# A change to a kernel

A Trainium2 kernel in raw Bass. Each change is traced through the code before it is run; then its result is given, and at the end why.

## The inputs

From the reference program:

~~~python
kernel_name = 'mk_decoder_postln_d1_seqx_r4_3a990d'
~~~

The reference program's inputs, by name, type and shape:

~~~text
x: float32 [4, 512, 512]
fside_BxS2xS2_0: float32 [4, 512, 512]
ctx_1024: float32 [4, 512, 256]
L0_attn_Wq: float32 [2048, 512]
L0_attn_Wk: float32 [512, 512]
L0_attn_Wv: float32 [512, 512]
L0_attn_Wo: float32 [512, 2048]
L0_ffn_up_weight: float32 [2048, 512]
L0_ffn_down_weight: float32 [512, 2048]
L0_ffn_up_scale: float32 [2048]
L0_ffn_down_scale: float32 [512]
L0_ffn_output_scale: float32 [1]
~~~

## The kernel

This version passes the check below. Parts that the changes do not touch are left out, as marked.

~~~python
from contextlib import ExitStack
import numpy as np
import concourse.bass as bass
from concourse import mybir
F32 = mybir.dt.float32
F32R = mybir.dt.float32r
BF16 = mybir.dt.bfloat16
ALU = mybir.AluOpType
ACT = mybir.ActivationFunctionType
AX = mybir.AxisListType
P = 128
B, L, D = 4, 512, 512
HQ, HKV, HD = 32, 8, 64
G = HQ // HKV
HF = HD // 2
KT = D // P
QT = L // P
TT = B * QT
SCALE = HD ** -0.5
MASKED = -1e38
# ... lines 21 to 27 stand in the diff
    with nc.sbuf_tensor("y", [P, TT, D], F32) as y, nc.sbuf_tensor("ident", [P, P], F32) as ident:
        build_attention(nc, x, x_t, wq_t, wkv_t, wo_t, cos_t, sin_t, y, ident)
        build_rest(nc, y, ident, fside, fside_t, ctx, ctx_t, up_t, down_t, up_s, down_s, out_s, out)
# ... lines 31 to 38 left out
def center(dve, link, yb, mv, std, inv):
    link(dve.reciprocal(inv, std))
    for t in range(QT):
        i = dve.tensor_scalar(yb[:, t, :], yb[:, t, :], mv[:, t, 0:1], inv[:, t:t + 1], ALU.subtract, ALU.mult)
    return i
def build_attention(nc, x, x_t, wq_t, wkv_t, wo_t, cos_t, sin_t, y, ident):
    with ExitStack() as es:
        def sb(name, shape, dt=F32):
            return es.enter_context(nc.sbuf_tensor(name, shape, dt))
        def pb(name, shape, dt=F32):
            return es.enter_context(nc.psum_tensor(name, shape, dt))
        def sem(name):
# ... lines 51 to 58 stand in the diff
        wkvT_hi = sb("wkvT_hi", [P, KT, P], F32R)
        wkvT_lo = sb("wkvT_lo", [P, KT, P], F32R)
        woT_hi = sb("woT_hi", [P, 2, D], F32R)
        woT_lo = sb("woT_lo", [P, 2, D], F32R)
        q_st = sb("q_st", [P, G, L], F32R)
        k_st = sb("k_st", [P, 2, 2, L], F32R)
        v_st = sb("v_st", [P, 2, KT, 3 * HD], F32R)
        cos_sb = sb("cos_sb", [P, L])
        sin_sb = sb("sin_sb", [P, L])
        mask = sb("mask", [P, L])
        q_tmp = sb("q_tmp", [P, 4, L])
        k_tmp = sb("k_tmp", [P, 2, L])
        probs = sb("probs", [P, 2, SCORES])
        pT_hi = sb("pT_hi", [P, PT_BLOCKS, P], F32R)
        pT_lo = sb("pT_lo", [P, PT_BLOCKS, P], F32R)
        o_part = sb("o_part", [P, L])
        o_sum = sb("o_sum", [P, L])
        o_hi = sb("o_hi", [P, 2, 2, L], F32R)
        o_lo = sb("o_lo", [P, 2, 2, L], F32R)
# ... lines 78 to 81 left out
        ln_stats = sb("ln_stats", [P, 2, QT, 6])
        ln_mv = sb("ln_mv", [P, 2, QT, 2])
# ... lines 84 to 90 stand in the diff
        x_in = [sem(f"x_in{b}") for b in range(B)]
        const_in = sem("const_in")
        raw_in = sem("raw_in")
        zeroed = sem("zeroed")
        consts = sem("consts")
        x_hi = sem("x_hi")
        x_lo = sem("x_lo")
        m0_full = sem("m0_full")
        m0_read = sem("m0_read")
        m1_full = sem("m1_full")
        m1_read = sem("m1_read")
        w_hi = sem("w_hi")
        w_lo = sem("w_lo")
# ... lines 104 to 119 left out
        exped = sem("exped")
        max_gate = sem("max_gate")
        v_gate = sem("v_gate")
        p_t = sem("p_t")
        p_hi = sem("p_hi")
        p_lo = sem("p_lo")
        pv = sem("pv")
# ... lines 127 to 129 left out
        r_repd = sem("r_repd")
# ... lines 131 to 134 left out
        o_his = sem("o_his")
        o_los = sem("o_los")
        def wait(eng, s, v):
# ... lines 138 to 148 stand in the diff
            return g * sum(len(w) for w in M0_ORDER) + (len(M0_BEFORE) + place(M0_ORDER, b, what))
        def m1_fill(g, b, what):
            if isinstance(g, int) and g == 0 and b == 0:
                assert what == "recip0"
                return 1
            return g * sum(len(w) for w in M1_ORDER) + (place(M1_ORDER, b, what) - (len(M1_ORDER[0]) - 1))
# ... lines 155 to 168 stand in the diff
            j = int(what[1]) if what != "kv" else 0
            if what[0] == "q":
                return [2, 0][j], *(t[:, 2 * j:2 * j + 2, :, :].rearrange("p k e c -> p (k e c)") for t in (wqT_hi, wqT_lo))
            if what == "kv":
                return 1, *(t[:, :, :].rearrange("p k c -> p (k c)") for t in (wkvT_hi, wkvT_lo))
# ... lines 174 to 182 stand in the diff
                for t in range([4, 1, 1, 1, 1][j]):
                    x_part(at)
# ... lines 185 to 212 stand in the diff
                sp.dma_start(y[:, b * QT:(b + 1) * QT, :], x_t[b].rearrange("p (k l) -> p k l", k=KT)).then_inc(x_in[b], 16)
            def load_x(b):
                sp.wait_ge(x_lo, KT * (b + 1))
                sp.dma_start(y[:, b * QT:(b + 1) * QT, :], x_v[b, :, :, :]).then_inc(x_in[b], 16)
            def move_k(u, buf):
                wait(sp, k_lo, u + 1)
                sp.dma_start(f32(k_st[HD:P, buf, 0, :]), f32(k_st[0:HD, buf, 0, :])).then_inc(k_dup, 16)
                sp.dma_start(f32(k_st[HD:P, buf, 1, :]), f32(k_st[0:HD, buf, 1, :])).then_inc(k_dup, 16)
            def move_q(u):
                for k, t in enumerate((1, 3, 0, 2)):
                    if k < 2:
                        sp.wait_ge(q_hi, u * 2 + (k + 1))
                    else:
                        sp.wait_ge(q_lo, u * 2 + (k - 1))
                    for h in range(G - 1):
                        wait(sp, scored, u * (4 * G) - (4 * G - 4 * h - 4))
                        sp.dma_start(f32(q_st[HF * k:HF * (k + 1), h, :]),
                                     q_tmp[HF * h:HF * (h + 1), t, :]).then_inc(q_moved, 16)
                for h in (G - 1,):
                    wait(sp, scored, u * (4 * G))
                    for k, t in enumerate((1, 3, 0, 2)):
                        sp.dma_start(f32(q_st[HF * k:HF * (k + 1), h, :]),
                                     q_tmp[HF * h:HF * (h + 1), t, :]).then_inc(q_moved_last, 16)
# ... lines 236 to 263 stand in the diff
            pool.wait_ge(zeroed, 1)
            pool.affine_select(out=ident[:, :], in_=ident[:, :], compare_op=ALU.not_equal, fill=1.0,
                               base=0, pattern=[[-1, P]], channel_multiplier=1).then_inc(consts, 1)
            pool.memset(mask[:, :], 0.0).then_inc(zeroed, 1)
            pool.memset(f32(pT_hi[:, 0, :]), 0.0).then_inc(consts, 1)
            pool.memset(f32(pT_lo[:, 0, :]), 0.0).then_inc(consts, 1)
            pool.wait_ge(zeroed, 2)
            pool.affine_select(out=mask[:, L - P:L], in_=mask[:, L - P:L], compare_op=ALU.is_ge, fill=MASKED,
# ... lines 272 to 275 left out
            def low_k(u, buf):
                pool.wait_ge(k_hi, u + 1)
                pool.tensor_tensor(k_st[0:HD, buf, 1, :], k_tmp[0:HD, 0, :], f32(k_st[0:HD, buf, 0, :]),
                                   ALU.subtract).then_inc(k_lo, 1)
            def rotate_q(u):
                pool.wait_ge(q_prod, (u + 1) * 4)
                pool.tensor_tensor(q_tmp[:, 0, :], q_tmp[:, 0, :], q_tmp[:, 1, :], ALU.subtract).then_inc(q_rot_even, 1)
                pool.tensor_tensor(q_tmp[:, 2, :], q_tmp[:, 2, :], q_tmp[:, 3, :], ALU.add).then_inc(q_rot_odd, 1)
            def low_q(u):
                for k in range(2):
                    pool.wait_ge(q_hi, u * 2 + (k + 1))
                    pool.tensor_tensor(q_tmp[:, 2 * k, :].bitcast(F32R), q_tmp[:, 2 * k, :], q_tmp[:, 2 * k + 1, :],
                                       ALU.subtract).then_inc(q_lo, 1)
            def low_weights(g, what):
                pool.wait_ge(w_hi, w_count(g, what))
                slot, hi, lo = weight_tiles(what)
                pool.tensor_tensor(lo, raw[:, slot, :], f32(hi), ALU.subtract).then_inc(w_lo, 1)
            def low_o(u, p, buf):
                pool.wait_ge(o_his, u * 2 + (p + 1))
                pool.tensor_tensor(o_lo[:, buf, p, :], o_sum[:, :], f32(o_hi[:, buf, p, :]),
                                   ALU.subtract).then_inc(o_los, 1)
            for what in ("q0", "q1", "kv"):
                low_weights(0, what)
            rotate_q(0)
            low_q(0)
# ... lines 301 to 339 stand in the diff
                act.wait_ge(m0_full, fill)
                act.activation(k_tmp[HD:P, 0, :], m0[HD:P, :], ACT.Copy).then_inc(v_copied, 1)
            def high_k(u, buf):
                act.wait_ge(k_rot, u + 1)
                wait(act, scored, (u - 1) * (4 * G))
                act.activation(k_st[0:HD, buf, 0, :], k_tmp[0:HD, 0, :], ACT.Copy).then_inc(k_hi, 1)
            def high_q(u, ks):
                for k in ks:
                    act.wait_ge((q_rot_even, q_rot_odd)[k], u + 1)
                    act.activation(q_tmp[:, 2 * k + 1, :].bitcast(F32R), q_tmp[:, 2 * k, :], ACT.Copy).then_inc(q_hi, 1)
            def high_v(fill, u, buf):
                act.wait_ge(m0_full, fill)
                wait(act, pv, (u - 1) * G)
                src = m0[:, 0:KT * HD].rearrange("p (k d) -> p k d", k=KT)
                act.activation(v_st[:, buf, :, 0:HD], src, ACT.Copy).then_inc(v_hi, 1)
                act.activation(v_st[:, buf, :, 2 * HD:3 * HD], src, ACT.Copy).then_inc(v_hi, 1)
            def exp(n, h, i):
                act.wait_ge(maxed, n * 4 + (i + 1))
                wait(act, r_done, n - 1)
# ... lines 359 to 364 stand in the diff
                a, c = (0, HD) if h % 2 == 0 else (HD, 0)
# ... lines 366 to 378 stand in the diff
                elif what == "kv":
                    copy_v(fill)
                elif what == "vT":
                    high_k(0, 0)
                    high_v(fill, 0, 0)
            for what in ("q0", "q1", "kv"):
                high_weights(0, what)
            prologue(x_part, step)
# ... lines 387 to 412 stand in the diff
                            x_part(t)
# ... lines 414 to 419 stand in the diff
                            exp(n + 1, (h + 1) % 2, 2)
                            exp(n + 1, (h + 1) % 2, 3)
                        if h == 0:
                            if nxt and prev:
                                high_k(u + 1, (b + 1) % 2)
                            if prev:
                                high_o(*before(g, b), 1)
                        if h == 1 and nxt:
                            high_v(m0_fill(g, b, "vT"), u + 1, (b + 1) % 2)
                        if h == 2:
# ... lines 430 to 438 stand in the diff
        def _(dve):
            def rope_k(u):
                dve.wait_ge(v_copied, u + 1)
                wait(dve, k_lo, u)
# ... lines 443 to 447 left out
                dve.sem_inc(m0_read, 1)
            def rope_q(fill, u, what):
                dve.wait_ge(m0_full, fill)
                if what == "even":
                    wait(dve, q_moved, u * (16 * 4 * (G - 1)))
                    wait(dve, q_moved_last, u * (16 * 4))
# ... lines 454 to 460 left out
                dve.sem_inc(m0_read, 1)
            def low_v(u, buf):
                dve.wait_ge(v_hi, (u + 1) * 2)
                dve.tensor_tensor(v_st[:, buf, :, HD:2 * HD], m0[:, 0:KT * HD].rearrange("p (k d) -> p k d", k=KT),
                                  f32(v_st[:, buf, :, 0:HD]), ALU.subtract).then_inc(m0_read, 1)
            def softmax_max(n, h, i):
                dve.wait_ge(scored, n * 4 + (i + 1))
                wait(dve, p_t, (n - 1) * 3)
                dve.sem_inc(max_gate, 1)
                dve.tensor_tensor_reduce(out=probs[:, h % 2, SO[i]:SO[i] + SW[i]], in0=ps_s[:, i % 2, 0:SW[i]],
                                         in1=mask[:, L - SW[i]:L], scale=-SCALE, scalar=3e38, op0=ALU.add,
                                         op1=ALU.min, accum_out=neg_max[:, h % 2, i:i + 1]).then_inc(maxed, 1)
            def add_o(n, h, q):
                dve.wait_ge(o_copied, n + 1)
                wait(dve, o_los, q)
# ... lines 476 to 490 stand in the diff
                links[0] += 1
# ... lines 492 to 504 stand in the diff
                elif what == "vT":
# ... lines 506 to 510 left out
            dve.wait_ge(consts, 4)
# ... lines 512 to 533 stand in the diff
                                softmax_max(n + 1, (h + 1) % 2, 1)
                            if k == 0 and (prev or h > 0):
                                add_o(n - 1, (h - 1) % G, u * 2 + (h - 1) // 2)
                        for t in x_later(g, b, h):
                            x_part(t)
# ... lines 539 to 550 stand in the diff
                        dve.reciprocal(r_inv[:, :, h // 2, h % 2], row_sum[:, h % 2, :]).then_inc(r_done, 1)
                        if h == 0:
                            if prev:
                                normalize(*before(g, b), 1)
                            if nxt:
                                rope_q(m0_fill(g, b, "odd"), u + 1, "odd")
                        if h == 1 and nxt:
                            low_v(u + 1, (b + 1) % 2)
                        if h == 2:
                            normalize(g, b, 0)
                            if nxt2:
                                rope_k(u + 2)
                        if h == 3:
# ... lines 564 to 570 stand in the diff
                            if p == 1:
                                dve.wait_ge(m1_full, recip_fill(g, b, 0))
                            elif prev:
# ... lines 574 to 587 stand in the diff
            for i in range(QT):
# ... lines 589 to 592 left out
        def _(pe):
            def product(dst, terms):
                for j, (a, c) in enumerate(terms):
# ... lines 596 to 599 left out
            def project(fill, b_next, what):
                pe.wait_ge(m0_read, fill - 1)
                if what == "vT":
                    pe.sem_inc(v_gate, 1)
                    for t in range(KT):
                        i = pe.transpose(m0[:, HD * t:HD * (t + 1)], k_tmp[HD:P, 0, P * t:P * (t + 1)],
                                         ident[HD:P, HD:P])
                    i.then_inc(m0_full, 1)
                    return
                terms = []
                for k in range(KT):
                    if what == "kv":
                        a = (wkvT_hi[:, k, :], wkvT_lo[:, k, :])
                    else:
                        e = {"even": 0, "odd": 1}[what]
                        a = (wqT_hi[:, k, e, :], wqT_lo[:, k, e, :])
                    terms += split_terms(*a, xT_hi[:, b_next, k, :], xT_lo[:, b_next, k, :])
                product(m0[:, :], terms).then_inc(m0_full, 1)
            def scores(n, u, h, buf, i):
                if h == 0 and i == 0:
                    pe.wait_ge(k_dup, (u + 1) * 32)
                    pe.wait_ge(q_moved, (u + 1) * (16 * 4 * (G - 1)))
                if h == G - 1 and i == 0:
                    pe.wait_ge(q_moved_last, (u + 1) * (16 * 4))
                wait(pe, maxed, n * 4 + (i - 1))
# ... lines 625 to 638 stand in the diff
                steps = [(0, slice(1, 5), 0, 1), (1, slice(5, 8), P, 2), (3, slice(0, 9, 8), 2 * P, 2), (2, slice(9, 11), 2 * P, 3)]
                for j, (kt, blocks, q0, need) in enumerate(steps):
                    pe.wait_ge(p_lo, n * 3 + need)
                    for s, pT in enumerate((pT_hi, pT_lo)):
                        i = pe.matmul(ps_o[:, q0:L], v_st[:, buf, kt, v0:v0 + P], pT[:, blocks, :],
                                      start=(j == 0 and s == 0), stop=(j == 3 and s == 1))
                i.then_inc(pv, 1)
# ... lines 646 to 652 stand in the diff
            def project_out(idx, u, buf, i, bank=m1[:, :]):
                if idx is not None:
                    pe.wait_ge(m1_read, idx - 1)
                pe.wait_ge(o_los, (u + 1) * 2)
                d = slice(P * i, P * (i + 1))
                terms = []
                for p in range(2):
                    terms += split_terms(o_hi[:, buf, p, d], o_lo[:, buf, p, d], woT_hi[:, p, :], woT_lo[:, p, :])
                product(bank, terms).then_inc(m1_full if idx is not None else tail_full, 1)
            pe.wait_ge(w_lo, w_count(0, "q1"))
            for j, what in enumerate(M0_BEFORE[:-1]):
                u = 1 if j == 4 else 0
                if what == "kv" and u == 0:
                    pe.wait_ge(w_lo, w_count(0, "kv"))
                if what == "vT":
                    pe.wait_ge(consts, 1)
                pe.wait_ge(x_lo, KT * (u + 1))
                project(j + 1, u, what)
            pe.wait_ge(consts, 4)
# ... lines 672 to 690 stand in the diff
                        if h == 0 and b != 1 and prev:
# ... lines 692 to 731 stand in the diff
I = D // 2
HT = 4 * D // P
# ... lines 734 to 776 left out
PIECES = 8
PIECE = HT * D * 2 // PIECES
def stages(chain, eng):
    return [s for _, e, c, s in PLAN if c == chain and e == eng and s[-1] != "+"]
def build_rest(nc, y, ident, fside, fside_t, ctx, ctx_t, up_t, down_t, up_s, down_s, out_s, out):
    with ExitStack() as es:
        def sb(name, shape, dt=F32):
            return es.enter_context(nc.sbuf_tensor(name, shape, dt))
        def pb(name, shape, dt=F32):
            return es.enter_context(nc.psum_tensor(name, shape, dt))
        def sem(name):
            return es.enter_context(nc.semaphore(name))
        def f32(ap):
            return ap.bitcast(F32)
        with nc.sbuf_tensor("stage", [P, PIECES // 2, PIECE], F32) as stage:
            pass
        x2T_hi = sb("x2T_hi", [P, 2, KT, L], F32R)
# ... lines 794 to 867 left out
        def wait(eng, s, v):
            if v > 0:
                eng.wait_ge(s, v)
        def x2_bank(t):
            return [p_b[:, :], pa[:, 0, :], pa[:, 1, :], p_b[:, :]][t]
        def after(eng, chain, e, b, stage_name):
            own = stages(chain, e)
            eng.wait_ge(done[chain + e], b * len(own) + own.index(stage_name) + 1)
        def ends(i, chain, e):
            i.then_inc(done[chain + e], 1)
        def run(eng, feed, a=None, b=None, f=None, n=None, s=None):
# ... lines 879 to 901 left out
        def _(sp):
            def piece(k):
                src = up_t if k < PIECES // 2 else down_t
                j = k % (PIECES // 2)
                sp.dma_start(stage[:, j, :], src[:, PIECE * j:PIECE * (j + 1)]).then_inc(piece_in[j], 16)
# ... lines 907 to 911 left out
            sp.dma_start(down_row[:, :], down_s.rearrange("(a d) -> a d", a=1).to_broadcast([P, D])).then_inc(small_in, 16)
# ... lines 913 to 951 left out
        def _(pool):
            pool.tensor_copy(ident8[:, :], ident[:, :]).then_inc(id_ready, 1)
            pool.memset(round_col[:, :], ROUND).then_inc(round_set, 1)
            def feed(p, j):
                n, _ = tile_of(p, j)
                if n is not None:
                    pool.wait_ge(hid_his, n + 1)
                    pool.tensor_tensor(hid_lo[:, n % 2, :], hid[:, n % 2, :], f32(hid_hi[:, n % 2, :]),
                                       ALU.subtract).then_inc(hid_los, 1)
# ... lines 961 to 973 left out
                    ends(pool.tensor_tensor(w_dn[:, t0 + 1, :], w_dn[:, t0 + 1, :], cm_b[:, :], ALU.mult), "B", "pool")
# ... lines 975 to 978 left out
                    ends(pool.tensor_tensor(y[:, n, :], y[:, n, :], pr[:, t % 2, :], ALU.add), "B", "pool")
# ... lines 980 to 986 left out
        def _(pe):
# ... lines 988 to 1068 left out
            def feed(p, j):
                n, m = tile_of(p, j)
                if n is not None:
# ... lines 1072 to 1076 left out
                    wait(pe, relued, n)
# ... lines 1078 to 1082 left out
                if m is not None:
                    b, h = divmod(m, HT)
                    pe.wait_ge(hid_los, m + 1)
                    for t in range(QT):
                        if h == 0:
                            wait(pe, dn_read, (b - 1) * QT + t + 1)
# ... lines 1089 to 1095 left out
        def _(act):
# ... lines 1097 to 1108 left out
            def a(b, name):
# ... lines 1110 to 1115 left out
                elif name[:6] == "xround":
                    after(act, "A", "dve", b, "xs")
                    wait(act, round_set, 1)
# ... lines 1119 to 1174 left out
            def feed(p, j):
                n, _ = tile_of(p, j)
                if n is not None:
# ... lines 1178 to 1180 left out
                    wait(act, hid_los, n - 1)
# ... lines 1182 to 1184 left out
                    act.activation(hid_hi[:, n % 2, :], hid[:, n % 2, :], ACT.Copy).then_inc(hid_his, 1)
            run("act", feed, a, b_, f, n_, signs)
        @block.vector
        def _(dve):
# ... lines 1189 to 1305 left out
            def f(b, name):
# ... lines 1307 to 1326 left out
                else:
                    dve.wait_ge(f_std, b + 1)
                    link(dve.reciprocal(norm_f[:, 1, :], norm_f[:, 0, :]))
                    for t in range(QT):
                        n = b * QT + t
                        dve.tensor_scalar(y[:, n, :], y[:, n, :], mv_f[:, t, 0:1], norm_f[:, 1, t:t + 1],
                                          ALU.subtract, ALU.mult).then_inc(f_done, 1)
# ... lines 1334 to 1378 left out
~~~

## The check

Each version is built for the chip and then run in the instruction-level simulator with its race detector on. The run must end, and the outputs must be finite and agree with the reference within bounds. A version can fail by a data race, a semaphore race, a deadlock, NaN or inf, wrong values, a read of memory that it has not written, or a refusal by the build. The simulator fills memory that was never written with NaN and refuses most reads of bytes that still belong to an earlier tile.

## Change 1, to the kernel above

~~~diff
--- before.py
+++ after.py
@@ -21,7 +21,9 @@
 SW = [P * (i + 1) for i in range(QT)]
 SO = [sum(SW[:i]) for i in range(QT)]
 SCORES = sum(SW)
-T_BANKS = [[(0, 0), (0, 1), (0, 2), (0, 3)], [(1, 1), (1, 2), (1, 3), (3, 3)], [(2, 2), (2, 3)]]
+T_BLOCKS = [[(0, 0), (0, 1), (0, 2), (0, 3)], [(1, 1), (1, 2), (1, 3), (3, 3)], [(2, 2), (2, 3)]]
+HALF = 2
+STEPS = B // HALF * HKV
 PT_FIRST = [1, 5, 9]
 PT_BLOCKS = 11
 def build(nc, x, x_t, wq_t, wkv_t, wo_t, fside, fside_t, ctx, ctx_t, up_t, down_t, up_s, down_s, out_s, cos_t, sin_t, out):
@@ -51,8 +53,8 @@
             return es.enter_context(nc.semaphore(name))
         def f32(ap):
             return ap.bitcast(F32)
-        xT_hi = sb("xT_hi", [P, B, KT, L], F32R)
-        xT_lo = sb("xT_lo", [P, B, KT, L], F32R)
+        xT_hi = sb("xT_hi", [P, HALF, KT, L], F32R)
+        xT_lo = sb("xT_lo", [P, HALF, KT, L], F32R)
         raw = sb("raw", [P, 3, D])
         wqT_hi = sb("wqT_hi", [P, KT, 2, P], F32R)
         wqT_lo = sb("wqT_lo", [P, KT, 2, P], F32R)
@@ -84,7 +86,7 @@
         ln_std = sb("ln_std", [P, 2, QT])
         ln_inv = sb("ln_inv", [P, 2, QT])
         ps_s = pb("ps_s", [P, 2, L])
-        ps_t = pb("ps_t", [P, 3, L])
+        ps_t = pb("ps_t", [P, 2, L])
         ps_o = pb("ps_o", [P, L])
         m0 = pb("m0", [P, L])
         m1 = pb("m1", [P, L])
@@ -138,11 +140,9 @@
             if not isinstance(v, int) or v > 0:
                 eng.wait_ge(s, v)
         M0_BEFORE = ["even", "odd", "kv", "vT", "kv", "even"]
-        M0_ORDER = [["odd", "vT", "kv", "even"]] * B
+        M0_ORDER = [["odd", "vT", "kv", "even"]] * HALF
         M1_ORDER = [["out3", "recip1", "out0", "out1", "recip0", "out2", "out3 early"],
-                    ["recip1", "out0", "out1", "recip0", "out2"],
-                    ["out3", "recip1", "out0", "out1", "recip0", "out2"],
-                    ["out3", "recip1", "out0", "out1", "recip0", "out2"]]
+                    ["recip1", "out0", "out1", "recip0", "out2"]]
         def place(order, b, what):
             return sum(len(w) for w in order[:b]) + order[b].index(what) + 1
         def m0_fill(g, b, what):
@@ -155,14 +155,18 @@
         def recip_fill(g, b, p):
             if p == 0:
                 return m1_fill(g, b, "recip0")
-            return m1_fill(g, b + 1, "recip1") if b < B - 1 else m1_fill(g + 1, 0, "recip1")
+            return m1_fill(g, b + 1, "recip1") if b < HALF - 1 else m1_fill(g + 1, 0, "recip1")
         def before(g, b):
-            return (g, b - 1) if b > 0 else (g - 1, B - 1)
-        U = HKV * B
+            return (g, b - 1) if b > 0 else (g - 1, HALF - 1)
+        U = STEPS * HALF
         tail_banks = [m1[:, :], m0[:, :], ps_s[:, 0, :], ps_s[:, 1, :]]
+        def is_step(g, k):
+            return isinstance(g, int) and g == k
+        def batch(g, b, half, back):
+            at = half * HALF + b - back
+            return at + HALF if not is_step(g, HKV) and back > b else at
         def weights_in(g, b, h):
-            last = isinstance(g, int) and g == HKV - 1
-            if b == 2 and not last:
+            if b == 0 and not is_step(g, STEPS - 1):
                 return [["kv"], ["q0", "q1"], [], []][h]
             return ["o0", "o1"] if (b, h) == (1, 0) else []
         def weight_tiles(what):
@@ -174,9 +178,10 @@
             return j, *(t[:, j, :] for t in (woT_hi, woT_lo))
         def w_count(g, what):
             if what[0] == "o":
-                return g * 5 + (4 + int(what[1]))
-            order = ["q0", "q1", "kv"] if isinstance(g, int) and g == 0 else ["kv", "q0", "q1"]
-            return g * 5 + (order.index(what) + 1)
+                return g * 5 + ((4 if is_step(g, STEPS - 1) else 7) + int(what[1]))
+            if is_step(g, 0):
+                return ["q0", "q1", "kv"].index(what) + 1
+            return g * 5 + (["kv", "q0", "q1"].index(what) - 1)
         def prologue(x_part, step):
             at = 0
             for j, what in enumerate(M0_BEFORE[:-1]):
@@ -185,28 +190,37 @@
                     at += 1
                 step(j + 1, what, 1 if j == 4 else 0)
         def x_later(g, b, h):
-            return range(8 + 4 * h, 12 + 4 * h) if isinstance(g, int) and g == 0 and b == 0 and h < 2 else []
-        def groups(eng, body):
-            body(0)
-            with eng.Fori(1, HKV - 1) as g:
-                body(g)
-            body(HKV - 1)
+            if is_step(g, HKV - 1) and h < 2:
+                return range(8 + 4 * b + 2 * h, 10 + 4 * b + 2 * h)
+            return []
+        def steps(eng, body):
+            body(0, 0)
+            with eng.Fori(1, HKV - 2) as g:
+                body(g, 0)
+            body(HKV - 2, 0)
+            body(HKV - 1, 0)
+            body(HKV, 1)
+            with eng.Fori(HKV + 1, STEPS - 2) as g:
+                body(g, 1)
+            body(STEPS - 2, 1)
+            body(STEPS - 1, 1)
         block = es.enter_context(nc.Block())
         @block.sync
         def _(sp):
             x_v = x.rearrange("b (t p) d -> b p t d", p=P)
-            def load_weights(g, items):
+            def load_weights(g, half, items):
+                w = g - HKV * half
                 for what in items:
                     slot = weight_tiles(what)[0]
                     if what == "kv":
-                        src = wkv_t[g, :, :]
+                        src = wkv_t[w, :, :]
                     else:
                         j = int(what[1])
-                        src = (wq_t if what[0] == "q" else wo_t)[g, :, D * j:D * (j + 1)]
+                        src = (wq_t if what[0] == "q" else wo_t)[w, :, D * j:D * (j + 1)]
                     sp.dma_start(raw[:, slot, :], src).then_inc(raw_in, 16)
-            load_weights(0, ["q0", "q1"])
+            load_weights(0, 0, ["q0", "q1"])
             sp.dma_start(y[:, 0:QT, :], x_t[0].rearrange("p (k l) -> p k l", k=KT)).then_inc(x_in[0], 16)
-            load_weights(0, ["kv"])
+            load_weights(0, 0, ["kv"])
             sp.dma_start(cos_sb[:, :], cos_t).then_inc(const_in, 16)
             sp.dma_start(sin_sb[:, :], sin_t).then_inc(const_in, 16)
             for b in range(1, B):
@@ -236,28 +250,28 @@
             move_q(0)
             move_k(0, 0)
             load_x(0)
+            sp.wait_ge(w_lo, w_count(0, "kv"))
+            load_weights(1, 0, ["q0", "q1", "kv"])
             sp.wait_ge(scored, 1)
             move_k(1, 1)
             load_x(1)
-            def body(g):
-                first = isinstance(g, int) and g == 0
-                last = isinstance(g, int) and g == HKV - 1
-                for b in range(B):
-                    u = g * B + b
+            def body(g, half):
+                last = is_step(g, STEPS - 1)
+                for b in range(HALF):
+                    u = g * HALF + b
+                    if not (last and b == HALF - 1):
+                        move_q(u + 1)
                     if b == 0:
-                        sp.wait_ge(w_lo, g * 5 + 3)
-                        load_weights(g, ["o0", "o1"])
-                    if b == 1 and not last:
-                        sp.wait_ge(w_lo, g * 5 + 5)
-                        load_weights(g + 1, ["q0", "q1", "kv"])
-                    if not (last and b == B - 1):
-                        move_q(u + 1)
-                    if not (last and b >= B - 2):
-                        move_k(u + 2, b % 2)
-                    if first and b == 0:
-                        load_x(2)
-                        load_x(3)
-            groups(sp, body)
+                        sp.wait_ge(w_lo, w_count(g - 1, "o1") if last else w_count(g + 1, "q1"))
+                        load_weights(g, half, ["o0", "o1"])
+                    if b == 1 and not (last or is_step(g, STEPS - 2)):
+                        sp.wait_ge(w_lo, w_count(g, "o1"))
+                        load_weights(g + 2, 1 if is_step(g, HKV - 1) or is_step(g, HKV - 2) else half, ["q0", "q1", "kv"])
+                    if not last:
+                        move_k(u + 2, b)
+                    if is_step(g, HKV - 1):
+                        load_x(HALF + b)
+            steps(sp, body)
         @block.gpsimd
         def _(pool):
             pool.memset(ident[:, :], 0.0).then_inc(zeroed, 1)
@@ -301,39 +315,41 @@
             for u in range(2):
                 rotate_k(u)
                 low_k(u, u)
-            def body(g):
-                first = isinstance(g, int) and g == 0
-                last = isinstance(g, int) and g == HKV - 1
-                for b in range(B):
-                    u = g * B + b
+            def body(g, half):
+                first = is_step(g, 0)
+                last = is_step(g, STEPS - 1)
+                for b in range(HALF):
+                    u = g * HALF + b
                     for what in weights_in(g, b, 0):
                         low_weights(g if what[0] == "o" else g + 1, what)
                     if not (first and b == 0):
-                        if not (last and b == B - 1):
+                        if not (last and b == HALF - 1):
                             low_k(u + 1, (b + 1) % 2)
                         low_o(u - 1, 1, (b + 1) % 2)
-                    if not (last and b == B - 1):
+                    if not (last and b == HALF - 1):
                         rotate_q(u + 1)
                         for what in weights_in(g, b, 1):
                             low_weights(g + 1, what)
                         low_q(u + 1)
                     low_o(u, 0, b % 2)
-                    if not (last and b >= B - 2):
+                    if not last:
                         rotate_k(u + 2)
-            groups(pool, body)
-            low_o(HKV * B - 1, 1, 1)
+            steps(pool, body)
+            low_o(U - 1, 1, 1)
         @block.scalar
         def _(act):
             def high_weights(g, what):
-                later = not (isinstance(g, int) and g == 0)
+                later = not is_step(g, 0)
                 if what[0] == "o":
-                    act.wait_ge(raw_in, g * 80 + 80)
+                    act.wait_ge(raw_in, g * 80 + (80 if is_step(g, STEPS - 1) else 128))
                     if later:
                         act.wait_ge(m1_full, m1_fill(g, 0, "out3 early"))
                 else:
-                    act.wait_ge(raw_in, g * 80 + 48)
-                    if later:
-                        act.wait_ge(m0_full, m0_fill(g - 1, 1, "kv") if what == "kv" else m0_fill(g - 1, 2, "odd"))
+                    act.wait_ge(raw_in, g * 80 + (16 if later else 48))
+                    if later and what != "kv":
+                        act.wait_ge(m0_full, m0_fill(g - 1, 0, "odd"))
+                    elif later:
+                        act.wait_ge(m0_full, 5 if is_step(g, 1) else m0_fill(g - 2, 1, "kv"))
                 slot, hi, _ = weight_tiles(what)
                 act.activation(hi, raw[:, slot, :], ACT.Copy).then_inc(w_hi, 1)
             def copy_v(fill):
@@ -359,6 +375,12 @@
                 act.activation(probs[:, h % 2, SO[i]:SO[i] + SW[i]], probs[:, h % 2, SO[i]:SO[i] + SW[i]], ACT.Exp,
                                bias=neg_max[:, h % 2, i:i + 1], scale=-1.0,
                                accum_out=row_sum[:, h % 2, i:i + 1]).then_inc(exped, 1)
+            def high_p(n, h, k):
+                act.wait_ge(p_t, n * 3 + (k + 1))
+                wait(act, pv, n)
+                w = len(T_BLOCKS[k])
+                act.activation(pT_hi[:, PT_FIRST[k]:PT_FIRST[k] + w, :],
+                               ps_t[:, (h + k) % 2, 0:P * w].rearrange("p (w c) -> p w c", c=P), ACT.Copy).then_inc(p_hi, 1)
             def copy_o(n, h):
                 act.wait_ge(pv, n + 1)
                 wait(act, o_added, n - 1)
@@ -366,13 +388,15 @@
                 act.activation(o_part[a:a + HD, :], ps_o[c:c + HD, :], ACT.Copy).then_inc(o_copied, 1)
             def high_o(g, b, p):
                 act.wait_ge(m1_read, recip_fill(g, b, p))
-                if not (isinstance(g, int) and g == 0 and b < 2):
+                if not is_step(g, 0):
                     act.wait_ge(m1_full, m1_fill(g, 0, "out3 early") if b == 1 else m1_fill(g, b, "out3"))
-                act.activation(o_hi[:, b % 2, p, :], o_sum[:, :], ACT.Copy).then_inc(o_his, 1)
+                act.activation(o_hi[:, b, p, :], o_sum[:, :], ACT.Copy).then_inc(o_his, 1)
             def x_part(t):
                 b, k = divmod(t, KT)
                 act.wait_ge(x_in[b], 16)
-                act.activation(xT_hi[:, b, k, :], y[:, t, :], ACT.Copy).then_inc(x_hi, 1)
+                if b >= HALF and k == 0:
+                    act.wait_ge(m0_full, m0_fill(HKV - 2, 1, "odd") if b == HALF else m0_fill(HKV - 1, 0, "odd"))
+                act.activation(xT_hi[:, b % HALF, k, :], y[:, t, :], ACT.Copy).then_inc(x_hi, 1)
             def step(fill, what, u):
                 if what == "odd":
                     high_q(0, (0, 1))
@@ -387,26 +411,21 @@
             high_k(1, 1)
             for i in range(QT):
                 exp(0, 0, i)
-            def body(g):
-                first = isinstance(g, int) and g == 0
-                last = isinstance(g, int) and g == HKV - 1
-                for b in range(B):
-                    u = g * B + b
-                    nxt = not (last and b == B - 1)
-                    nxt2 = not (last and b >= B - 2)
+            def body(g, half):
+                first = is_step(g, 0)
+                last = is_step(g, STEPS - 1)
+                for b in range(HALF):
+                    u = g * HALF + b
+                    nxt = not (last and b == HALF - 1)
+                    nxt2 = not last
                     prev = not (first and b == 0)
                     for h in range(G):
                         n = u * G + h
                         more = nxt or h < G - 1
                         if prev or h > 0:
                             copy_o(n - 1, (h - 1) % G)
-                        for k in range(3):
-                            act.wait_ge(p_t, n * 3 + (k + 1))
-                            wait(act, pv, n)
-                            w = len(T_BANKS[k])
-                            act.activation(pT_hi[:, PT_FIRST[k]:PT_FIRST[k] + w, :],
-                                           ps_t[:, k, 0:P * w].rearrange("p (w c) -> p w c", c=P),
-                                           ACT.Copy).then_inc(p_hi, 1)
+                        high_p(n, h, 0)
+                        high_p(n, h, 1)
                         for what in weights_in(g, b, h):
                             high_weights(g if what[0] == "o" else g + 1, what)
                         for t in x_later(g, b, h):
@@ -414,6 +433,7 @@
                         if more:
                             exp(n + 1, (h + 1) % 2, 0)
                             exp(n + 1, (h + 1) % 2, 1)
+                        high_p(n, h, 2)
                         if h == 1 and nxt:
                             high_q(u + 1, (0, 1))
                         if more:
@@ -430,9 +450,9 @@
                             if nxt2:
                                 copy_v(m0_fill(g, b, "kv"))
                             high_o(g, b, 0)
-            groups(act, body)
-            copy_o(HQ * B - 1, 3)
-            high_o(HKV - 1, B - 1, 1)
+            steps(act, body)
+            copy_o(U * G - 1, 3)
+            high_o(STEPS - 1, HALF - 1, 1)
             act.wait_ge(ln_var, 2)
             act.activation(ln_std[:, :, :], ln_std[:, :, :], ACT.Sqrt).then_inc(ln_root, 1)
         @block.vector
@@ -476,15 +496,16 @@
                 a = HD * (h % 2)
                 dve.tensor_tensor(o_sum[a:a + HD, :], ps_o[a:a + HD, :], o_part[a:a + HD, :], ALU.add).then_inc(o_added, 1)
             def normalize(g, b, p):
-                u = g * B + b
+                u = g * HALF + b
                 dve.wait_ge(m1_full, recip_fill(g, b, p))
                 dve.wait_ge(o_added, u * G + (2 * p + 2))
                 dve.tensor_tensor(o_sum[:, :], o_sum[:, :], m1[:, :], ALU.mult).then_inc(m1_read, 1)
-            def add_y(g, b, what):
-                if isinstance(g, int) and g == 0:
-                    dve.wait_ge(x_in[(b - (2 if what == "out3" else 1)) % B], 32)
+            def add_y(g, b, half, what):
+                to = batch(g, b, half, 2 if what == "out3" else 1)
+                if b == 1 and (is_step(g, 0) or is_step(g, HKV)):
+                    dve.wait_ge(x_in[to], 32)
                 dve.wait_ge(m1_full, m1_fill(g, b, what))
-                t = ((b - (2 if what == "out3" else 1)) % B) * QT + int(what[3])
+                t = to * QT + int(what[3])
                 dve.tensor_tensor(y[:, t, :], y[:, t, :], m1[:, :], ALU.add).then_inc(m1_read, 1)
             links = [0]
             def link(i):
@@ -492,13 +513,13 @@
                 i.then_inc(ln_step, 1)
                 dve.wait_ge(ln_step, links[0])
             def norm_variance(b):
-                dve.wait_ge(m1_read, m1_fill(HKV - 1, (b + 2) % B, "out3"))
+                dve.wait_ge(m1_read, m1_fill(HKV, 0, "out3 early"))
                 yb = y[:, b * QT:(b + 1) * QT, :]
                 variance(dve, link, yb, ln_stats[:, b], ln_mv[:, b], ln_std[:, b, :]).then_inc(ln_var, 1)
             def x_part(t):
                 b, k = divmod(t, KT)
                 dve.wait_ge(x_hi, t + 1)
-                dve.tensor_tensor(xT_lo[:, b, k, :], y[:, t, :], f32(xT_hi[:, b, k, :]), ALU.subtract).then_inc(x_lo, 1)
+                dve.tensor_tensor(xT_lo[:, b % HALF, k, :], y[:, t, :], f32(xT_hi[:, b % HALF, k, :]), ALU.subtract).then_inc(x_lo, 1)
             def step(fill, what, u):
                 if what == "kv":
                     rope_k(u)
@@ -512,22 +533,22 @@
             for i in range(QT):
                 softmax_max(0, 0, i)
             rope_q(len(M0_BEFORE), 1, "even")
-            def body(g):
-                first = isinstance(g, int) and g == 0
-                last = isinstance(g, int) and g == HKV - 1
-                for b in range(B):
-                    u = g * B + b
-                    nxt = not (last and b == B - 1)
-                    nxt2 = not (last and b >= B - 2)
+            def body(g, half):
+                first = is_step(g, 0)
+                last = is_step(g, STEPS - 1)
+                for b in range(HALF):
+                    u = g * HALF + b
+                    nxt = not (last and b == HALF - 1)
+                    nxt2 = not last
                     prev = not (first and b == 0)
                     for h in range(G):
                         n = u * G + h
                         more = nxt or h < G - 1
                         for k in range(3):
                             dve.wait_ge(p_hi, n * 3 + (k + 1))
-                            w = len(T_BANKS[k])
+                            w = len(T_BLOCKS[k])
                             d = slice(PT_FIRST[k], PT_FIRST[k] + w)
-                            dve.tensor_tensor(pT_lo[:, d, :], ps_t[:, k, 0:P * w].rearrange("p (w c) -> p w c", c=P),
+                            dve.tensor_tensor(pT_lo[:, d, :], ps_t[:, (h + k) % 2, 0:P * w].rearrange("p (w c) -> p w c", c=P),
                                               f32(pT_hi[:, d, :]), ALU.subtract).then_inc(p_lo, 1)
                             if k == 0 and more:
                                 softmax_max(n + 1, (h + 1) % 2, 0)
@@ -539,12 +560,12 @@
                         if more:
                             softmax_max(n + 1, (h + 1) % 2, 2)
                             softmax_max(n + 1, (h + 1) % 2, 3)
-                        if first and (b, h) == (B - 1, G - 1):
-                            dve.wait_ge(x_in[B - 1], 32)
+                        if (is_step(g, 0) or is_step(g, HKV)) and (b, h) == (HALF - 1, G - 1):
+                            dve.wait_ge(x_in[half * HALF + HALF - 1], 32)
                         if h == 0 and b != 1 and prev:
-                            add_y(g, b, "out3")
+                            add_y(g, b, half, "out3")
                         if h > 0 and prev:
-                            add_y(g, b, f"out{h - 1}")
+                            add_y(g, b, half, f"out{h - 1}")
                         dve.wait_ge(exped, n * 4 + 4)
                         if h % 2 == 0:
                             wait(dve, r_repd, u * 2 + h // 2)
@@ -564,7 +585,7 @@
                             if nxt2:
                                 rope_q(m0_fill(g, b, "even"), u + 2, "even")
                             if b == 0 and prev:
-                                add_y(g, b, "out3 early")
+                                add_y(g, b, half, "out3 early")
                         if h % 2 == 1:
                             p = h // 2
                             dve.wait_ge(r_done, n + 1)
@@ -574,14 +595,14 @@
                                 dve.wait_ge(m1_full, recip_fill(*before(g, b), 1))
                             dve.tensor_copy(r_rep[:, :, :, :],
                                             r_inv[:, :, p, :].unsqueeze(3).to_broadcast([P, QT, 2, HD])).then_inc(r_repd, 1)
-                        if last and b == B - 1 and h in (1, 2):
+                        if last and b == HALF - 1 and h in (1, 2):
                             norm_variance(h - 1)
-            groups(dve, body)
+            steps(dve, body)
             add_o(U * G - 1, 3, U * 2 - 1)
-            dve.wait_ge(m1_full, m1_fill(HKV, 0, "out3"))
+            dve.wait_ge(m1_full, m1_fill(STEPS, 0, "out3"))
             t = (B - 2) * QT + QT - 1
             dve.tensor_tensor(y[:, t, :], y[:, t, :], m1[:, :], ALU.add).then_inc(m1_read, 1)
-            normalize(HKV - 1, B - 1, 1)
+            normalize(STEPS - 1, HALF - 1, 1)
             dve.wait_ge(ln_root, 1)
             for b in range(2):
                 link(center(dve, link, y[:, b * QT:(b + 1) * QT, :], ln_mv[:, b], ln_std[:, b, :], ln_inv[:, b, :]))
@@ -625,14 +646,13 @@
                 w = max(2 * P, SW[i])
                 product(ps_s[:, i % 2, 0:w], [(q_st[:, h, P * i:P * (i + 1)], k_st[:, buf, s, 0:w]) for s in range(2)]
                         ).then_inc(scored, 1)
-            def transpose_probs(n, h):
-                for k, blocks in enumerate(T_BANKS):
-                    wait(pe, p_lo, (n - 1) * 3 + (k + 1))
-                    pe.wait_ge(exped, n * 4 + 4)
-                    for c, (kt, qt) in enumerate(blocks):
-                        at = SO[qt] + P * kt
-                        i = pe.transpose(ps_t[:, k, P * c:P * (c + 1)], probs[:, h % 2, at:at + P], ident[:, :])
-                    i.then_inc(p_t, 1)
+            def transpose_probs(n, h, k):
+                wait(pe, p_lo, n * 3 + (k - 1))
+                pe.wait_ge(exped, n * 4 + 4)
+                for c, (kt, qt) in enumerate(T_BLOCKS[k]):
+                    at = SO[qt] + P * kt
+                    i = pe.transpose(ps_t[:, (h + k) % 2, P * c:P * (c + 1)], probs[:, h % 2, at:at + P], ident[:, :])
+                i.then_inc(p_t, 1)
             def values(n, h, buf):
                 wait(pe, o_added, n)
                 v0 = 0 if h % 2 == 0 else HD
@@ -646,7 +666,7 @@
             def recips(g, b, p):
                 idx = recip_fill(g, b, p)
                 wait(pe, m1_read, idx - 1)
-                pe.wait_ge(r_repd, (g * B + b) * 2 + (p + 1))
+                pe.wait_ge(r_repd, (g * HALF + b) * 2 + (p + 1))
                 for i in range(QT):
                     last = pe.transpose(m1[:, P * i:P * (i + 1)], r_rep[:, i, :, :].rearrange("p a d -> p (a d)"), ident[:, :])
                 last.then_inc(m1_full, 1)
@@ -672,19 +692,20 @@
             for i in range(QT):
                 scores(0, 0, 0, 0, i)
             project(len(M0_BEFORE), 1, "even")
-            def body(g):
-                first = isinstance(g, int) and g == 0
-                last = isinstance(g, int) and g == HKV - 1
-                for b in range(B):
-                    u = g * B + b
-                    nxt = not (last and b == B - 1)
-                    nxt2 = not (last and b >= B - 2)
+            def body(g, half):
+                first = is_step(g, 0)
+                last = is_step(g, STEPS - 1)
+                for b in range(HALF):
+                    u = g * HALF + b
+                    nxt = not (last and b == HALF - 1)
+                    nxt2 = not last
                     prev = not (first and b == 0)
                     for h in range(G):
                         n = u * G + h
                         more = nxt or h < G - 1
                         ahead = (n + 1, u, h + 1, b % 2) if h < G - 1 else (n + 1, u + 1, 0, (b + 1) % 2)
-                        transpose_probs(n, h)
+                        transpose_probs(n, h, 0)
+                        transpose_probs(n, h, 1)
                         if more:
                             scores(*ahead, 0)
                             scores(*ahead, 1)
@@ -692,40 +713,41 @@
                             project_out(m1_fill(g, b, "out3"), u - 2, b % 2, 3)
                         if h > 0 and prev and (b, h) != (1, 1):
                             project_out(m1_fill(g, b, f"out{h - 1}"), u - 1, (b + 1) % 2, h - 1)
+                        transpose_probs(n, h, 2)
                         if more:
                             scores(*ahead, 2)
                             scores(*ahead, 3)
                         if h == 0:
                             if nxt:
-                                project(m0_fill(g, b, "odd"), (b + 1) % B, "odd")
+                                project(m0_fill(g, b, "odd"), (b + 1) % HALF, "odd")
                             if prev:
                                 recips(*before(g, b), 1)
                         if h == 1 and nxt:
-                            project(m0_fill(g, b, "vT"), (b + 1) % B, "vT")
+                            project(m0_fill(g, b, "vT"), (b + 1) % HALF, "vT")
                         if (b, h) == (1, 1):
                             pe.wait_ge(w_lo, w_count(g, "o1"))
                             project_out(m1_fill(g, b, "out0"), u - 1, 0, 0)
                         if h == 2:
                             if nxt2:
-                                if first and b < 2:
-                                    pe.wait_ge(x_lo, KT * (b + 3))
-                                if b == 2:
+                                if is_step(g, HKV - 1):
+                                    pe.wait_ge(x_lo, KT * (HALF + b + 1))
+                                if b == 0:
                                     pe.wait_ge(w_lo, w_count(g + 1, "kv"))
-                                project(m0_fill(g, b, "kv"), (b + 2) % B, "kv")
+                                project(m0_fill(g, b, "kv"), b, "kv")
                             recips(g, b, 0)
                         if h == 3:
                             if nxt2:
-                                if b == 2:
+                                if b == 0:
                                     pe.wait_ge(w_lo, w_count(g + 1, "q1"))
-                                project(m0_fill(g, b, "even"), (b + 2) % B, "even")
+                                project(m0_fill(g, b, "even"), b, "even")
                             if b == 0 and prev:
                                 project_out(m1_fill(g, b, "out3 early"), u - 1, (b + 1) % 2, 3)
                         values(n, h, b % 2)
-            groups(pe, body)
-            project_out(m1_fill(HKV, 0, "out3"), U - 2, 0, 3)
-            recips(HKV - 1, B - 1, 1)
-            pe.wait_ge(m1_read, m1_fill(HKV, 0, "recip1"))
-            pe.wait_ge(m0_read, m0_fill(HKV - 1, 2, "vT"))
+            steps(pe, body)
+            project_out(m1_fill(STEPS, 0, "out3"), U - 2, 0, 3)
+            recips(STEPS - 1, HALF - 1, 1)
+            pe.wait_ge(m1_read, m1_fill(STEPS, 0, "recip1"))
+            pe.wait_ge(m0_read, m0_fill(STEPS - 1, 0, "vT"))
             pe.wait_ge(maxed, U * G * 4)
             for i in range(QT):
                 project_out(None, U - 1, 1, i, tail_banks[i])
~~~

### Trace

1. Hunks in order.
 - Constants: T_BANKS becomes T_BLOCKS; HALF=2 and STEPS=16 are added.
 - xT_hi/xT_lo hold 2 batches instead of 4. ps_t goes from 3 banks to 2.
 - M0_ORDER and M1_ORDER now cover two units per step (8 and 12 fills).
 - recip_fill, before, weights_in, w_count and x_later are re-indexed, and batch is added. `groups` becomes `steps`, with two loops and six fixed bodies.
 - SP: weight loads move one step earlier for q/kv; load_x(2) and load_x(3) move to step 7.
 - Pool, ACT, DVE, PE: bodies over HALF, thresholds on raw_in, w_lo, w_hi, m0_full, m1_full. high_p is split out, and the third transpose block is issued after two scores.
 - DVE: add_y takes its batch from `batch`; norm_variance waits on step 8.

2. Does ps_t with two banks lose data? The bank is `(h + k) % 2`. Head 0 uses 0,1,0; head 1 uses 1,0,1; head 2 uses 0,1,0; head 3 uses 1,0,1; then head 0 begins at 0. Fill m=3n+k strictly alternates, so the previous tenant is m-2. PE runs `wait(pe, p_lo, n * 3 + (k - 1))`, which is exactly the count after m-2. DVE's p_lo follows `dve.wait_ge(p_hi, ...)`, so the ACT read is covered too. For n=0, k=2 the wait is 1; k=0 and 1 skip. No two engines meet in one bank: ACT reads after p_t, DVE after p_hi, PE after p_lo.

3. Can the new order of block 2 hang? PE at head n does blocks 0 and 1, scores 0 and 1, project_out, then block 2 waiting p_lo 3n+1. That needs high_p(n,h,0), which waits p_t 3n+1 and pv n, both earlier on PE. ACT does high_p 0 and 1, exp(n+1) 0 and 1, then high_p 2. exp 1 needs softmax_max 1, which the partly hidden DVE loop shows among the k iterations ahead of k=2's wait. Scores 0 and 1 need maxed 4n+3 and 4n+4, from head n itself, so no cycle there.

4. project_out precedes block 2: what does it need? out0 at (b=0,h=1) waits m1_read of recip1, from normalize at the end of DVE's h=0, and o_los 2u, from Pool's low_o(u-1,1). Pool reaches that after low_weights kv(g+1) and low_k(u+1); ACT issues both highs in h=0. out1 and out2 wait on add_y or normalize of the preceding head. out3 at h=0 waits out2's read at the previous h=3. All lie behind.

5. m1 numbering: a step has 7+5 fills. Step 0 has recip0 only at b=0 (fill 1); b=1's recip1 is place 8-6=2. After step 15 the count is 192-6=186, and m1_fill(16,0,"out3")=187, recip1=188. PE's issue order at b=0 (out3, recip1, out0, out1, recip0, out2, early) and b=1 matches the lists.

6. Weight counters. raw_in: step 0 gives 48, the prologue load of step 1 gives 96, o(0) 128, step 2 176, o(1) 208. Code: q/kv g*80+16 gives 96 and 176; o g*80+128 gives 128 and 208. At the end: q/kv(15) 1216; o(14) 1248; o(15) 1280 = 15*80+80. w_lo: 1–3, then kv/q0/q1(1)=4,5,6, o(0)=7,8, kv(2)=9. Code: 5-1=4, 7, 8, 10-1=9. At the end kv(15)=74..76, o(14)=77,78, o(15)=79,80, matching 75+4. Since later DMAs are issued only after w_lo shows the previous group consumed, no partial increment of a later DMA can fill a wait; the Trainium skill warns that two in-flight DMAs sharing a semaphore can, and here the waited total is always everything issued.

7. raw reuse: o0,o1 take slots 0,1 and are loaded after `w_count(g + 1, "q1")`, the last of kv/q0/q1. The next q/kv load follows o1. On the last step the wait is w_count(14,"o1")=78. Every slot's readers are done.

8. Weight tiles overwritten while read? kv(g+1) replaces kv(g), last read by fill (g-1,1,"kv"); ACT, called with g+1, waits `m0_fill(g - 2, 1, "kv")` in that argument, the same fill, or 5 for step 1 (fifth of M0_BEFORE). q(g+1) waits (g,0,"odd"), the last use of q(g). o(g) waits (g,0,"out3 early"), the last use of o(g-1). Readers: kv at (b=0,h=2), even at h=3 and out0 at (1,1) all wait w_lo.

9. xT slots recycled at step 7. Slot 0's last old reader is odd for u=14, at (6,1,h=0); ACT waits m0_fill(6,1,"odd"). Slot 1's is odd for u=15 at (7,0,h=0); ACT waits m0_fill(7,0,"odd"). x_later gives 8,9 | 10,11 | 12,13 | 14,15, so x_hi and x_lo counts stay in order. PE waits x_lo 12 before kv for u=16 and 16 before u=17. DVE's low parts lie in h<2, before PE's h=2 need.

10. y: which batch? Step 8,b=0: out3 gives 2-2=0, others 1. Step 8,b=1 gives 2. Step 9,b=0: out3 0+2=2, others 3. Step 1,b=0: -2+2=0, -1+2=1. These agree with u-2 and u-1. Reload: load_x(2) and load_x(3) wait x_lo 12 and 16; DVE waits x_in[2] at (8,1) and x_in[3] at (8,1,h=3), before batch 3's first add at step 9. norm_variance waits the step-8 early read, the last add to batch 1; batch 0's came earlier.

11. SP order as a hang risk: at (g,0) move_q(u+1), the w_lo wait, o loads, then move_k(u+2), which needs Pool's low_k in (g,1). That Pool part sits after low o0,o1, whose loads are already issued. At (g,1) move_q waits scored of its own unit, so q/kv(g+2) are issued well before ACT's use at (g+1,0). load_x(3) trails move_k(17), served in (8,0), ahead of DVE's need.

12. Loops: bodies 0, 1..5, 6, 7, 8, 9..13, 14, 15, with the exclusive end that the old form used. `w = g - HKV * half` with g+2 gives 3..7 in each loop; steps 6 and 7 pass half=1 and give 0 and 1. high_o skips only step 0; symbolic g-1=0 gives a threshold of 1, harmless. `m1_fill(0,0,..)` is called only with recip0, so the assert holds.

13. o_hi reuse: buffer b is freed by out3 (g,0) or early (g,0), as waited. SBUF and PSUM both shrink, so space is no issue. Hidden lines might still name an old helper, which cannot be checked.

14. Weighing: no count or index disagrees. The riskiest new access is the overwrite of xT slots at step 7, closed by `act.wait_ge(m0_full, m0_fill(HKV - 2, 1, "odd") if b == HALF else m0_fill(HKV - 1, 0, "odd"))`; the ps_t reuse is closed by the p_lo wait. The forecast is a pass.

Verdict before the run: it passes the check (chance of passing: 88 in 100).

### Result

The version passed the check. It also gave the right result on a Trainium2 chip.

## Why change 1 passed

A near version deadlocked:

~~~text
DeadlockException: Deadlock detected!
simulate(): machine quiescent with 14 timeline(s) still parked — deadlock:
  Core 0: DVE waits for PE, PE waits for DVE.
  The program has branches, so an instruction said to be still to come may never run.
  Core 0: DVE is stuck at I-14986 (FusedRegOps, just before kernel.py:502): m1_full (Sem112) is 10 and must be >= 11. PE I-7418 (Matmult, kernel.py:617) adds 1 on each pass of its loop, and PE is stuck in that loop at I-7663; 85 more instructions would add to it.
[cut]
~~~

From that version to this one:

~~~diff
--- before.py
+++ after.py
@@ -497,5 +497,5 @@
                 dve.tensor_tensor(o_sum[a:a + HD, :], ps_o[a:a + HD, :], o_part[a:a + HD, :], ALU.add).then_inc(o_added, 1)
             def normalize(g, b, p):
-                u = g * B + b
+                u = g * HALF + b
                 dve.wait_ge(m1_full, recip_fill(g, b, p))
                 dve.wait_ge(o_added, u * G + (2 * p + 2))
@@ -667,5 +667,5 @@
                 idx = recip_fill(g, b, p)
                 wait(pe, m1_read, idx - 1)
-                pe.wait_ge(r_repd, (g * B + b) * 2 + (p + 1))
+                pe.wait_ge(r_repd, (g * HALF + b) * 2 + (p + 1))
                 for i in range(QT):
                     last = pe.transpose(m1[:, P * i:P * (i + 1)], r_rep[:, i, :, :].rearrange("p a d -> p (a d)"), ident[:, :])
~~~

The easiest place to break is a unit count still scaled by the old step. The code's rule: a step now holds HALF = 2 units, so every cumulative threshold that counts units must use `g * HALF + b`. At step 0 the old and new formulas agree; at step 1, unit 0 they give 4 and 2.

In `recips(1, 0, 0)` the kept line `pe.wait_ge(r_repd, (g * HALF + b) * 2 + (p + 1))` asks for 5: four copies from units 0 and 1, one from unit 2's head 1. With `g * B + b` it asks for 9, which DVE cannot reach without passing `normalize`. That call waits m1_full for `m1_fill(1, 0, "recip0")` = 12 + 5 - 6 = 11.

The message agrees: DVE is stuck with m1_full at 10, needing 11, just before `normalize`'s multiply. PE's exact wait is not printed, but DVE is stopped ahead of its own differing line, the o_added wait, so the only differing line that can hold PE is this r_repd wait.

The old scale in `normalize` would then ask o_added for 18, where 10 adds exist by head 2; that wait comes second and was not run alone. In the older passing kernel `g * B + b` was right, because a step held B units.

The trace in hindsight. The forecast was right. Steps 5 and 6, with 8 to 10, decided it by recounting fills, weights and slots. Step 5 recounted m1 numbering but not the r_repd and o_added thresholds; Step 1's list omits `normalize` and `recips`, the two places where the near version hung.

Step 3 is false in "the partly hidden DVE loop": those lines are printed, and `softmax_max` 0 and 1 both stand under `k == 0`, ahead even of the wait for k=1. Its conclusion stands.

Step 13 left a doubt about hidden lines naming an old helper; the pass settles it. The pass also settles the hang questions of steps 3, 4 and 11.

To carry over. When a loop step is made to cover fewer units, recompute every cumulative semaphore threshold at the second step, where the old and new scales first differ, including those in helpers called from the loop.
